# A change to a kernel

A Trainium2 kernel in Tile for eight cores. Each change is traced through the code before it is run; then its result is given, and at the end why.

## The inputs

From the reference program:

~~~python
kernel_name = 'mk_seq_postln_d1_jaxref_r8_65a276'
~~~

The reference program's inputs, by name, type and shape, before any split over the cores:

~~~text
L0_attn_hidden: bfloat16 [8, 256, 128]
L0_attn_W_in: bfloat16 [128, 1028]
L0_attn_dt_bias: bfloat16 [4]
L0_attn_A_log: bfloat16 [4]
L0_attn_norm_weight: bfloat16 [256]
L0_attn_W_out: bfloat16 [256, 128]
L0_ffn_shared_w1: bfloat16 [128, 512]
L0_ffn_shared_b1: bfloat16 [512]
L0_ffn_shared_w2: bfloat16 [512, 128]
L0_ffn_shared_b2: bfloat16 [128]
L0_ffn_router_w: bfloat16 [128, 8]
L0_ffn_router_b: bfloat16 [8]
L0_ffn_exp_w1: bfloat16 [8, 128, 512]
L0_ffn_exp_b1: bfloat16 [8, 512]
L0_ffn_exp_w2: bfloat16 [8, 512, 128]
L0_ffn_exp_b2: bfloat16 [8, 128]
~~~

## The kernel

This version passes the check below.

~~~python
import ml_dtypes
import numpy as np
from concourse import mybir
BF = mybir.dt.bfloat16
F32 = mybir.dt.float32
I32 = mybir.dt.int32
ACT = mybir.ActivationFunctionType
ALU = mybir.AluOpType
ENG = mybir.EngineType
PI = float(np.pi)
def input_shard_spec():
    return {"L0_attn_hidden": (("core_a", "core_b", "hbm"), None, None)}
def kernel(tc, ins, outs):
    nc = tc.nc
    out = outs[0]
    g = lambda n: ins[n]
    hid, W_in = g("L0_attn_hidden"), g("L0_attn_W_in")
    PE, ACTE, DVE, POOL, SP = nc.tensor, nc.scalar, nc.vector, nc.gpsimd, nc.sync
    u = np.arange(128)
    tri_np = (u[:, None] <= u[None, :]).astype(np.float32)
    mask_np = np.where(u[None, :] < u[:, None], -1e30, 0.0)
    hsel_np = (u[:, None] // 32 == np.arange(4)[None, :]).astype(np.float32)
    cb_np = np.concatenate([tri_np, np.ones((128, 128)), mask_np, hsel_np], axis=1)
    invf = (1.0 / 10000.0 ** (np.arange(32, dtype=np.float32) / 32)) / (2 * np.pi)
    cf_np = np.tile(invf, 4)[:, None].astype(np.float32).view(ml_dtypes.bfloat16)
    cb_d = nc.inline_tensor(np.concatenate([cb_np.astype(ml_dtypes.bfloat16), cf_np], axis=1), name="cb_const")
    with (
        tc.sbuf_pool(name="w", bufs=1) as wp,
        tc.sbuf_pool(name="a", bufs=1) as ap,
        tc.sbuf_pool(name="hs", bufs=4) as hsp,
        tc.psum_pool(name="ps", bufs=1) as ps,
        tc.manual_schedule(engines={ENG.Activation, ENG.DVE, ENG.PE, ENG.Pool, ENG.SP}),
    ):
        TT, TS, STT = DVE.tensor_tensor, DVE.tensor_scalar, DVE.scalar_tensor_tensor
        act, mm = ACTE.activation, PE.matmul
        def T(shape, dt, name):
            return ap.tile(shape, dt, name=name)
        def W(shape, name):
            return wp.tile(shape, BF, name=name)
        def P(shape, dt, name, tag):
            return ps.tile(shape, dt, name=name, tag=tag)
        x = W([128, 2, 128], "x")
        SP.dma_start(out=x[:], in_=hid[0].rearrange("(c p) d -> p c d", p=128))
        cb = W([128, 390], "cb")
        win = W([128, 516], "win")
        win2 = W([128, 512], "win2")
        ACTE.dma_start(out=win[:], in_=W_in[:, 512:1028])
        SP.dma_start(out=win2[:], in_=W_in[:, 0:512])
        SP.dma_start(out=cb[:], in_=cb_d[:, :])
        ACTE.preload_act_table_set("natural_log_exp_and_others")
        identb = W([128, 128], "identb")
        POOL.memset(identb[:], 1.0)
        POOL.affine_select(out=identb[:], in_=identb[:], pattern=[[-1, 128]], compare_op=ALU.is_equal, fill=0.0, base=0, channel_multiplier=1)
        dtb = W([1, 4], "dtb")
        POOL.dma_start(out=dtb[:], in_=g("L0_attn_dt_bias")[None, :])
        alog = W([128, 4], "alog")
        POOL.dma_start(out=alog[:], in_=g("L0_attn_A_log")[None, :].to_broadcast([128, 4]))
        consts = {}
        for nm, v in (("mhalf", -0.5), ("halfpi", PI / 2), ("eps6", 1e-6), ("eps5", 1e-5)):
            t = wp.tile([128, 1], F32, name=nm)
            POOL.memset(t[:], v)
            consts[nm] = t
        mhalf, halfpi, eps6, eps5 = (consts[k] for k in ("mhalf", "halfpi", "eps6", "eps5"))
        groups = [(1, 2, 3), (4, 5), (6, 7, 8), (0,)]
        late = (1, 2, 3)
        where = {e: (k, i) for k, es in enumerate(groups) for i, e in enumerate(es)}
        w1t = [W([128, len(es), 512], f"w1_{k}") for k, es in enumerate(groups)]
        wr = [W([128, len(es), 512], f"wr_{k}") for k, es in enumerate(groups)]
        w1src = [g("L0_ffn_exp_w1")[es[0] - 1:es[-1]] if es[0] else g("L0_ffn_shared_w1")[None, :, :] for es in groups]
        b1src = [g("L0_ffn_exp_b1")[es[0] - 1:es[-1]] if es[0] else g("L0_ffn_shared_b1")[None, :] for es in groups]
        w2t = [W([128, 1, 4, 128], "w2s"), W([128, 4, 4, 128], "w2a"), W([128, 4, 4, 128], "w2b")]
        w2src = [g("L0_ffn_shared_w2")[None, :, :], g("L0_ffn_exp_w2")[0:4], g("L0_ffn_exp_w2")[4:8]]
        wout = W([128, 2, 128], "wout")
        nw = W([128, 2], "nw")
        rw = W([128, 8], "rw")
        rb = W([128, 8], "rb")
        b2 = W([128, 128], "b2")
        b1 = W([1, 3, 512], "b1")
        POOL.memset(rb[:], 0.0)
        POOL.memset(b2[:], 0.0)
        def load_w1(eng, k, rows):
            eng.dma_start(out=w1t[k][0:rows], in_=w1src[k][:, 0:rows, :].rearrange("e d f -> d e f"))
        def load_wr(eng, k):
            eng.dma_start(out=wr[k][:], in_=w1src[k][:, 127, :][None, :, :].to_broadcast([128, len(groups[k]), 512]))
        def load_b1(eng, k):
            eng.dma_start(out=w1t[k][127:128], in_=b1src[k][None, :, :])
        def load_w2(eng, k):
            eng.dma_start(out=w2t[k][:], in_=w2src[k].rearrange("e (p j) d -> p e j d", j=4))
        SP.dma_start(out=wout[:], in_=g("L0_attn_W_out").rearrange("(c p) d -> p c d", p=128))
        SP.dma_start(out=nw[:], in_=g("L0_attn_norm_weight").rearrange("(c p) -> p c", p=128))
        load_w1(POOL, 0, 128)
        POOL.dma_start(out=b1[:, 0:3, :], in_=b1src[0][None, :, :])
        POOL.dma_start(out=rw[:], in_=g("L0_ffn_router_w")[:, :])
        POOL.dma_start(out=rb[0:1, :], in_=g("L0_ffn_router_b")[None, :])
        load_w1(SP, 1, 127)
        load_wr(SP, 1)
        load_b1(SP, 1)
        load_w2(SP, 1)
        load_w1(SP, 2, 127)
        load_wr(SP, 2)
        load_b1(SP, 2)
        load_w2(SP, 2)
        load_w1(SP, 3, 127)
        load_wr(SP, 3)
        load_b1(SP, 3)
        load_w2(SP, 0)
        SP.dma_start(out=b2[0:8, :], in_=g("L0_ffn_exp_b2")[:, :])
        SP.dma_start(out=b2[8:9, :], in_=g("L0_ffn_shared_b2")[None, :])
        load_wr(SP, 0)
        def w1v(e):
            return w1t[where[e][0]][:, where[e][1], :]
        def w2v(e):
            return w2t[0][:, 0] if e == 0 else w2t[1 + (e - 1) // 4][:, (e - 1) % 4]
        def fold(e, eng=POOL, cols=slice(0, 512)):
            k, i = where[e]
            eng.tensor_tensor(out=w1t[k][0:127, i, cols], in0=w1t[k][0:127, i, cols], in1=wr[k][0:127, i, cols], op=ALU.subtract)
        tri256, trib = cb[:, 0:256], cb[:, 0:128]
        onesb, maskb, hsel = cb[:, 128:256], cb[:, 256:384], cb[:, 384:388]
        cf = cb[:, 388:390].bitcast(F32)
        ones_row = W([1, 128], "ones_row")
        DVE.memset(ones_row[:], 1.0)
        xT = T([128, 258], BF, "xT")
        DVE.memset(xT[:, 256:258], 0.0)
        x1T = [T([128, 128], BF, f"x1T_{c}") for c in range(2)]
        x1Tf = [T([128, 128], BF, f"x1Tf_{c}") for c in range(2)]
        for c in range(2):
            DVE.memset(x1T[c][96:128, :], 1.0)
        stx = [T([128, 6], F32, f"stx{c}") for c in range(2)]
        mvx = [T([128, 2], F32, f"mvx{c}") for c in range(2)]
        vxe = [T([128, 1], F32, f"vxe{c}") for c in range(2)]
        mx2 = [T([128, 1], F32, f"mx2{c}") for c in range(2)]
        cxs = [T([128, 128], BF, f"cx{c}") for c in range(2)]
        ct = [T([128, 128], BF, f"ct{c}") for c in range(2)]
        for c in range(2):
            POOL.memset(cxs[c][:], 0.0)
            POOL.memset(cxs[c][:, 8:9], 1.0)
        mean1 = T([128, 1], BF, "mean1")
        POOL.memset(mean1[:], 1.0 / 256)
        fill_n = [0]
        zeros = W([128, 512], "zeros")
        DVE.memset(zeros[:], 0.0)
        def fill(n, tag):
            f = P([128, 512], F32, f"fill{fill_n[0]}", tag)
            fill_n[0] += 1
            for _ in range(n):
                mm(f[:], lhsT=zeros[:, 0:128], rhs=zeros[:], start=True, stop=True)
        fill(3, "b7")
        xt_ps = P([128, 256], BF, "xt_ps", "b0")
        for c in range(2):
            PE.transpose(xt_ps[:, c * 128:(c + 1) * 128], x[:, c, :], identb[:])
        DVE.bn_stats(out=stx[0][:], in_=x[:, 0, :])
        DVE.tensor_copy(out=xT[:, 0:256], in_=xt_ps[:])
        DVE.bn_stats(out=stx[1][:], in_=x[:, 1, :])
        dt_ps = P([128, 2, 2, 4], F32, "dt_ps", "b1")
        for sh in range(2):
            for c in range(2):
                mm(dt_ps[:, sh, c, :], lhsT=xT[:, sh + c * 128: sh + c * 128 + 128], rhs=win[:, 512:516],
                   start=(sh == 0 and c == 0), stop=False, skip_group_check=True)
        mm(dt_ps[:], lhsT=ones_row[:], rhs=dtb[0:1, None, None, :].to_broadcast([1, 2, 2, 4]), start=False, stop=True, skip_group_check=True)
        pb = P([128, 2, 256], F32, "pb", "b3")
        pc = P([128, 2, 256], F32, "pc", "b4")
        px = P([128, 2, 256], F32, "px", "b5")
        pz = P([128, 2, 256], F32, "pz", "b6")
        for eo in range(2):
            mm(pb[:, eo, :], lhsT=win[:, eo:256:2], rhs=xT[:, 0:256], start=True, stop=True)
        for eo in range(2):
            mm(pc[:, eo, :], lhsT=win[:, 256 + eo:512:2], rhs=xT[:, 0:256], start=True, stop=True)
        for c in range(2):
            mm(pz[:, c, :], lhsT=win2[:, c * 128:(c + 1) * 128], rhs=xT[:, 0:256], start=True, stop=True)
        vm = T([128, 2, 2, 4], F32, "vm")
        TS(out=vm[:], in0=dt_ps[:], scalar1=40.0, scalar2=None, op0=ALU.min)
        for c in range(2):
            DVE.bn_aggr(out=mvx[c][:], in_=stx[c][:])
        eA = T([128, 4], F32, "eA")
        act(eA[:], alog[:], ACT.Exp)
        ee = T([128, 2, 2, 4], F32, "ee")
        act(ee[:], vm[:], ACT.Exp)
        ll = T([128, 2, 2, 4], F32, "ll")
        act(ll[:], ee[:], ACT.Ln, bias=1.0)
        ACTE.preload_act_table_set("silu_and_others")
        dth = T([128, 2, 4], BF, "dth")
        TT(out=dth[:], in0=dt_ps[:, 0], in1=ll[:, 0], op=ALU.max)
        dt = T([128, 2, 2, 4], F32, "dt")
        TT(out=dt[:], in0=dt_ps[:], in1=ll[:], op=ALU.max)
        dtl = T([128, 2, 4], BF, "dtl")
        TT(out=dtl[:], in0=dt[:, 0], in1=dth[:], op=ALU.subtract)
        eAb = eA[:, None, :].to_broadcast([128, 2, 4])
        dta = T([128, 2, 4], BF, "dta")
        STT(out=dta[:], in0=dt[:, 0], scalar=-1.0, in1=eAb, op0=ALU.mult, op1=ALU.mult)
        ndta = T([128, 2, 4], BF, "ndta")
        TT(out=ndta[:], in0=dt[:, 0], in1=eAb, op=ALU.mult)
        cum = [P([128, 128], F32, f"cum{c}", ["b2", "b0"][c]) for c in range(2)]
        for c in range(2):
            steps = [(t, b) for t in (dth, dtl) for b in range(c + 1)]
            for n, (t, b) in enumerate(steps):
                for h in range(4):
                    mm(cum[c][32 * h:32 * h + 32, :], lhsT=t[:, b, h:h + 1].to_broadcast([128, 32]), rhs=(trib if b == c else onesb),
                       start=(n == 0), stop=(n == len(steps) - 1), skip_group_check=True, tile_position=(0, 32 * h))
        for c in range(2):
            TS(out=mx2[c][:], in0=mvx[c][:, 0:1], scalar1=2.0, scalar2=None, op0=ALU.mult)
            TS(out=vxe[c][:], in0=mvx[c][:, 1:2], scalar1=1e-5, scalar2=None, op0=ALU.add)
        bc = T([128, 2, 4, 128], BF, "bc")
        DVE.tensor_copy(out=bc[:, :, 0:2, :].rearrange("p c e t -> p e c t"), in_=pb[:].rearrange("p e (c t) -> p e c t", c=2))
        act(bc[:, :, 2:4, :].rearrange("p c e t -> p e c t"), pc[:].rearrange("p e (c t) -> p e c t", c=2), ACT.Copy)
        sz = T([128, 2, 256], BF, "sz")
        act(sz[:], pz[:], ACT.Silu)
        sn = [T([128, 128], BF, f"sn{c}") for c in range(2)]
        cs = [T([128, 128], BF, f"cs{c}") for c in range(2)]
        S2PI = 2 * PI * (1 - 2.0 ** -22)
        ki = [T([128, 128], I32, f"ki{c}") for c in range(2)]
        fr = [T([128, 128], F32, f"fr{c}") for c in range(2)]
        fa = [T([128, 128], F32, f"fa{c}") for c in range(2)]
        for c in range(2):
            TS(out=ki[c][:], in0=cum[c][:], scalar1=cf, scalar2=None, op0=ALU.mult)
        for c in range(2):
            STT(out=fr[c][:], in0=cum[c][:], scalar=cf, in1=ki[c][:], op0=ALU.mult, op1=ALU.subtract)
            act(sn[c][:], fr[c][:], ACT.Sin, scale=S2PI)
            STT(out=fa[c][:], in0=fr[c][:], scalar=-1.0, in1=fr[c][:], op0=ALU.mult, op1=ALU.max)
            act(cs[c][:], fa[c][:], ACT.Sin, scale=-S2PI, bias=halfpi[:, 0:1])
        ACTE.preload_act_table_set("natural_log_exp_and_others")
        for c in range(2):
            mm(px[:, c, :], lhsT=xT[:, c * 128:(c + 1) * 128], rhs=win2[:, 256:512], start=True, stop=True)
        D = T([128, 3, 4, 128], BF, "D")
        q_ps = P([128, 2, 4], F32, "q_ps", "b2")
        prod = T([128, 2, 2, 128], BF, "prod")
        def decay(k, tag):
            sb, tb = ((0, 0), (0, 1), (1, 1))[k]
            da = P([128, 4, 128], F32, f"da{k}", tag)
            steps = [(trib, ndta[:, sb, :, None].to_broadcast([128, 4, 128]))]
            if sb == tb:
                steps.append((identb[:], maskb[:, None, :].to_broadcast([128, 4, 128])))
            else:
                steps.append((onesb, dta[:, sb, :, None].to_broadcast([128, 4, 128])))
            for n, (l, r) in enumerate(steps):
                mm(da[:], lhsT=l, rhs=r, start=(n == 0), stop=False, skip_group_check=True)
            for h in range(4):
                mm(da[:, h, :], lhsT=dta[:, tb, h:h + 1].to_broadcast([128, 128]), rhs=trib, start=False, stop=(h == 3), skip_group_check=True)
            return da
        p1 = [T([128, 4, 128], BF, f"p1_{c}") for c in range(2)]
        p2 = [T([128, 4, 128], BF, f"p2_{c}") for c in range(2)]
        def rope_product(eng, c, dst, w):
            eng.tensor_tensor(out=dst[c][:], in0=bc[:, c], in1=w[c][:, None, :].to_broadcast([128, 4, 128]), op=ALU.mult)
        er = T([128, 2, 2, 128], BF, "er")
        orr = T([128, 2, 2, 128], BF, "orr")
        def rope_sums(eng, c):
            eng.tensor_tensor(out=er[:, c], in0=p1[c][:, 0::2, :], in1=p2[c][:, 1::2, :], op=ALU.subtract)
            eng.tensor_tensor(out=orr[:, c], in0=p2[c][:, 0::2, :], in1=p1[c][:, 1::2, :], op=ALU.add)
        def qprod():
            for c in range(2):
                POOL.tensor_tensor(out=prod[:, c], in0=bc[:, c, 0:2, :], in1=bc[:, c, 2:4, :], op=ALU.mult)
            for c in range(2):
                for eo in range(2):
                    mm(q_ps[:, c, :], lhsT=prod[:, c, eo, :], rhs=hsel, start=(c == 0 and eo == 0), stop=(eo == 1), skip_group_check=True)
        whh = T([128, 2, 4], F32, "whh")
        gq = T([128, 2, 4], F32, "gq")
        xw = T([128, 2, 4, 64], BF, "xw")
        xg = T([128, 2, 4, 64], BF, "xg")
        def weigh(c, dst, wt):
            TT(out=dst[:, c], in0=px[:, c, :].rearrange("p (h q) -> p h q", h=4), in1=wt[:, c, :, None].to_broadcast([128, 4, 64]), op=ALU.mult)
        da0 = decay(0, "b7")
        wo = W([128, 2, 128], "wo")
        POOL.tensor_tensor(out=wo[:], in0=wout[:], in1=nw[:, :, None].to_broadcast([128, 2, 128]), op=ALU.mult)
        qprod()
        da1 = decay(1, "b0")
        POOL.tensor_tensor(out=whh[:], in0=dt[:, 0], in1=dt[:, 1], op=ALU.add)
        POOL.tensor_scalar(out=whh[:], in0=whh[:], scalar1=0.5, scalar2=None, op0=ALU.mult)
        rope_product(DVE, 0, p2, sn)
        rope_product(DVE, 0, p1, cs)
        rope_product(POOL, 1, p1, cs)
        rope_sums(DVE, 0)
        STT(out=gq[:], in0=q_ps[:], scalar=-0.5, in1=dt[:, 1], op0=ALU.mult, op1=ALU.mult)
        rope_product(DVE, 1, p2, sn)
        rope_sums(POOL, 1)
        M = T([128, 3, 4, 128], BF, "M")
        s = [P([128, 3, 128], F32, f"s{h}", ["b3", "b4", "b6", "b1"][h]) for h in range(4)]
        def scores(sb, t0, t1, col):
            for k, t in enumerate((er, orr)):
                for h in range(4):
                    rs = slice(32 * h, 32 * h + 32)
                    mm(s[h][:, col:col + t1 - t0, :], lhsT=t[rs, sb, 0, :], rhs=t[rs, t0:t1, 1, :], start=(k == 0), stop=(k == 1), skip_group_check=True, tile_position=(32 * h, 0))
        scores(0, 0, 1, 0)
        weigh(0, xw, whh)
        weigh(0, xg, gq)
        act(D[:, 0], da0[:], ACT.Exp)
        act(D[:, 1], da1[:], ACT.Exp)
        yT = [P([128, 2, 128], F32, f"yT{c}", ["b7", "b5"][c]) for c in range(2)]
        def y_first(c):
            for pr in range(2):
                mm(yT[c][:, pr, :], lhsT=xg[:, c, 2 * pr:2 * pr + 2, :], rhs=identb[:], start=(pr == 0), stop=False, skip_group_check=True)
        def y_add(c, blk, sb, h, stop):
            po = slice(64 * (h % 2), 64 * (h % 2) + 64)
            mm(yT[c][po, h // 2, :], lhsT=xw[:, sb, h, :], rhs=M[:, blk, h, :], start=False, stop=stop, skip_group_check=True)
        da2 = decay(2, "b2")
        act(D[:, 2], da2[:], ACT.Exp)
        y_first(0)
        for h in range(4):
            TT(out=M[:, 0, h, :], in0=s[h][:, 0, :], in1=D[:, 0, h, :], op=ALU.mult)
        for h in range(4):
            y_add(0, 0, 0, h, True)
        MB = lambda h: TT(out=M[:, 1:3, h, :], in0=s[h][:, 1:3, :], in1=D[:, 1:3, h, :], op=ALU.mult)
        yg = [T([128, 2, 128], BF, f"yg{c}") for c in range(2)]
        sq = [T([128, 2, 128], BF, f"sq{c}") for c in range(2)]
        o_ps = [P([128, 128], F32, f"o{c}", ["b0", "b5"][c]) for c in range(2)]
        ss_ps = [P([128, 1], F32, f"ss{c}", ["b2", "b4"][c]) for c in range(2)]
        small = lambda nm: T([128, 1], F32, nm)
        r1 = [T([128, 128], F32, f"r1{c}") for c in range(2)]
        x1b = [T([128, 128], BF, f"x1b{c}") for c in range(2)]
        def gate(c):
            TT(out=yg[c][:], in0=yT[c][:], in1=sz[:, :, c * 128:(c + 1) * 128], op=ALU.mult)
        def oproj(c):
            for k in range(2):
                mm(o_ps[c][:], lhsT=yg[c][:, k, :], rhs=wo[:, k, :], start=(k == 0), stop=(k == 1))
        def sumsq(c):
            for k in range(2):
                mm(ss_ps[c][:], lhsT=sq[c][:, k, :], rhs=mean1[:], start=(k == 0), stop=(k == 1))
        def rsqrt_act(src, eps, nm):
            l, r = small("l" + nm), small("r" + nm)
            act(l[:], src, ACT.Ln, bias=eps[:, 0:1] if eps else 0.0)
            act(r[:], l[:], ACT.Exp, scale=-0.5)
            return r
        def rsqrt_pool(src, nm):
            r = small("r" + nm)
            POOL.tensor_tensor(out=r[:], in0=src, in1=mhalf[:], op=ALU.pow)
            return r
        def plus(src, eps, nm):
            t = small(nm)
            TS(out=t[:], in0=src, scalar1=eps, scalar2=None, op0=ALU.add)
            return t[:]
        def stats(src, nm):
            st, mv = T([128, 6], F32, f"st{nm}"), T([128, 2], F32, f"mv{nm}")
            DVE.bn_stats(out=st[:], in_=src)
            DVE.bn_aggr(out=mv[:], in_=st[:])
            return mv
        def norm(out_, src, mv, r):
            TS(out=out_, in0=src, scalar1=mv[:, 0:1], scalar2=r[:, 0:1], op0=ALU.subtract, op1=ALU.mult)
        def ostats(c):
            mvo = stats(o_ps[c][:], f"o{c}")
            return mvo, ocov(c, mvo)
        def ocov(c, mvo):
            return ocov2(c, mvo, ocov1(c))
        def ocov1(c):
            junk = T([128, 128], BF, f"junk{c}")
            sxo = small(f"sxo{c}")
            STT(out=junk[:], in0=o_ps[c][:], scalar=2.0 / 128, in1=x[:, c, :], op0=ALU.mult, op1=ALU.mult, accum_out=sxo[:])
            return sxo
        def ocov2(c, mvo, sxo):
            nc2 = small(f"nc2{c}")
            STT(out=nc2[:], in0=mvo[:, 0:1], scalar=mx2[c][:, 0:1], in1=sxo[:], op0=ALU.mult, op1=ALU.subtract)
            return nc2
        def varsum(c, r, mvo, nc2):
            return varsum2(c, r, varsum1(c, r, mvo, nc2))
        def varsum1(c, r, mvo, nc2):
            t1 = small(f"t1{c}")
            STT(out=t1[:], in0=mvo[:, 1:2], scalar=r[:, 0:1], in1=nc2[:], op0=ALU.mult, op1=ALU.subtract)
            return t1
        def varsum2(c, r, t1):
            var = small(f"var{c}")
            STT(out=var[:], in0=t1[:], scalar=r[:, 0:1], in1=vxe[c][:], op0=ALU.mult, op1=ALU.add)
            return var
        def resid(c, r, mvo):
            STT(out=r1[c][:], in0=o_ps[c][:], scalar=r[:, 0:1], in1=x[:, c], op0=ALU.mult, op1=ALU.add)
            m = small(f"m1{c}")
            STT(out=m[:], in0=mvo[:, 0:1], scalar=r[:, 0:1], in1=mvx[c][:, 0:1], op0=ALU.mult, op1=ALU.add)
            return m
        def tr(c, tag):
            xp = P([128, 128], BF, f"x1t{c}", tag)
            PE.transpose(xp[:], x1b[c][:], identb[:])
            if c:
                DVE.tensor_copy(out=x1T[c][0:127, :], in_=xp[0:127, :])
            if c:
                act(x1Tf[c][:], xp[:], ACT.Copy)
            else:
                DVE.tensor_copy(out=x1Tf[c][:], in_=xp[:])
                DVE.tensor_copy(out=x1T[c][0:127, :], in_=x1Tf[c][0:127, :])
        for h in range(4):
            act(xw[:, 1, h, :], px[:, 1, 64 * h:64 * h + 64], ACT.Copy, scale=whh[:, 1, h:h + 1])
        scores(0, 1, 2, 1)
        scores(1, 1, 2, 2)
        gate(0)
        TT(out=sq[0][:], in0=yg[0][:], in1=yg[0][:], op=ALU.mult)
        oproj(0)
        sumsq(0)
        fold(4)
        sc = [T([128, 2, 128], BF, f"sc{h}") for h in (2, 3)]
        for h in (2, 3):
            act(sc[h - 2][:], s[h][:, 1:3, :], ACT.Copy)
            POOL.tensor_tensor(out=M[:, 1:3, h, :], in0=sc[h - 2][:], in1=D[:, 1:3, h, :], op=ALU.mult)
        for e in (5, 6, 7):
            fold(e)
        rr = rsqrt_act(ss_ps[0][:], eps6, "ra")
        for h in range(4):
            act(xg[:, 1, h, :], px[:, 1, 64 * h:64 * h + 64], ACT.Copy, scale=gq[:, 1, h:h + 1])
        sto = T([128, 6], F32, "sto0")
        DVE.bn_stats(out=sto[:], in_=o_ps[0][:])
        sxo = ocov1(0)
        mvo = T([128, 2], F32, "mvo0")
        DVE.bn_aggr(out=mvo[:], in_=sto[:])
        var = varsum(0, rr, mvo, ocov2(0, mvo, sxo))
        m1 = resid(0, rr, mvo)
        rr = rsqrt_act(var[:], None, "la")
        ACTE.preload_act_table_set("gelu_and_others")
        fill(6, "b7")
        MB(0)
        TS(out=x1b[0][:], in0=r1[0][:], scalar1=m1[:, 0:1], scalar2=rr[:, 0:1], op0=ALU.subtract, op1=ALU.mult)
        MB(1)
        acc = [T([128, 128], F32, f"acc{c}") for c in range(2)]
        every = [wp.tile([64, 8, 256], BF, name=f"every{c}") for c in range(2)]
        items = [(0, e) for e in (1, 2, 3, 4, 5, 6, 7, 8, 0)] + [(1, e) for e in (4, 5, 6, 7, 8, 1, 2, 3, 0)]
        hts, hps, ytile = {}, {}, {}
        cbn, cbb = {}, {}
        ybank = {}
        def hbank(i):
            c, e = items[i]
            return P([128, 4, 128], F32, f"h_{c}_{e}", ["b6", "b1", "b3"][i % 3])
        def bias1(i, hp):
            c, e = items[i]
            if c == 0 and e in late:
                for j in range(4):
                    mm(hp[:, j, :], lhsT=b1[0:1, (e - 1) % 4, j::4], rhs=ones_row[:], start=(j == 0), stop=False, skip_group_check=True)
        def ffn1(i):
            c, e = items[i]
            pre = i in hps
            hp = hps[i] if pre else hbank(i)
            plain = c == 0 and e in late
            if not pre:
                bias1(i, hp)
            for j in range(4):
                mm(hp[:, j, :], lhsT=w1v(e)[:, j::4], rhs=(x1Tf if plain else x1T)[c][:], start=not plain, stop=True, skip_group_check=True)
            ht = hsp.tile([128, 4, 128], BF, name=f"ht_{c}_{e}", tag="ht")
            act(ht[:], hp[:], ACT.Gelu)
            hts[i] = ht
        def ffn2(i):
            c, e = items[i]
            if i == 17:
                for j in range(4):
                    mm(accp["t"][:], lhsT=hts[i][:, j, :], rhs=w2v(e)[:, j, :], start=False, stop=False, skip_group_check=True)
                return None
            if i % 2 == 0:
                ybank[0] = P([128, 2, 128], F32, f"y_{i}", ["b7", "b2", "b4", "b0", "b7", "b2", "b4", "b7", "b2"][i // 2])
            yp = ybank[0][:, i % 2, :]
            ytile[i] = ybank[0]
            ht = hts.pop(i)
            for j in range(4):
                mm(yp, lhsT=ht[:, j, :], rhs=w2v(e)[:, j, :], start=(j == 0 and i % 2 == 0), stop=(j == 3 and e > 0), skip_group_check=True)
            if i == 9:
                mm(ybank[0][:, 0, :], lhsT=ct[0][:], rhs=b2[:], start=False, stop=True, skip_group_check=True)
            def add():
                if e == 0:
                    TT(out=acc[c][:], in0=yp, in1=acc[c][:], op=ALU.add)
                elif i == 0:
                    STT(out=acc[c][:], in0=yp, scalar=cbn[c][:, e - 1:e], in1=x1b[c][:], op0=ALU.mult, op1=ALU.add)
                else:
                    STT(out=acc[c][:], in0=yp, scalar=cbn[c][:, e - 1:e], in1=acc[c][:], op0=ALU.mult, op1=ALU.add)
            return add
        accp, ysb = {}, {}
        def weight(i, n):
            e = items[i][1]
            ysb[i] = (T([128, n, 128], BF, f"ys_{i}"), n)
            if i == 9:
                STT(out=ysb[i][0][:, 0, :], in0=ytile[i][:, 1, :], scalar=cbn[1][:, e - 1:e], in1=x1b[1][:], op0=ALU.mult, op1=ALU.add)
                return
            TT(out=ysb[i][0][:], in0=ytile[i][:, i % 2:i % 2 + n, :], in1=cbn[1][:, e - 1:e - 1 + n, None].to_broadcast([128, n, 128]), op=ALU.mult)
        def acc_add(i):
            t, n = ysb[i]
            if i == 9:
                accp["t"] = P([128, 128], F32, "accp", "b0")
            for k in range(n):
                mm(accp["t"][:], lhsT=identb[:], rhs=t[:, k, :], start=(i == 9), stop=(i == 16), skip_group_check=True)
        def acc_bias():
            mm(accp["t"][:], lhsT=ct[1][:], rhs=b2[:], start=False, stop=False, skip_group_check=True)
        def router1(c, full=True):
            lgt = P([128, 256], F32, f"lg{c}", ["b0", "b5"][c])
            lg = lgt[:, 0:8]
            if c:
                ctps[0] = lgt[:, 128:256]
            mm(lg[:], lhsT=onesb, rhs=rb[:], start=True, stop=False)
            mm(lg[:], lhsT=x1Tf[c][:], rhs=rw[:], start=False, stop=True)
            mx = T([128, 8], F32, f"mx{c}")
            DVE.max(out=mx[:], in_=lg[:])
            df = T([128, 8], F32, f"df{c}")
            TS(out=df[:], in0=lg[:], scalar1=mx[:, 0:1], scalar2=None, op0=ALU.subtract)
            return (lg, mx, router_tanh(c, lg, mx, df)) if full else (lg, mx, df)
        def router_tanh(c, lg, mx, df):
            th = T([128, 8], F32, f"th{c}")
            act(th[:], df[:], ACT.Tanh, scale=0.5)
            return th
        def router2(c, lg, mx, th):
            om = T([128, 8], F32, f"om{c}")
            zz, se, dn, rc = small(f"zz{c}"), small(f"se{c}"), small(f"dn{c}"), small(f"rc{c}")
            ex = T([128, 8], F32, f"ex{c}")
            em = T([128, 8], F32, f"em{c}")
            cn = T([128, 8], F32, f"cn{c}")
            cx = cxs[c]
            cbn[c], cbb[c] = cn, cx
            TS(out=om[:], in0=th[:], scalar1=-1.0, scalar2=1.0, op0=ALU.mult, op1=ALU.add)
            yield
            DVE.reciprocal(out=om[:], in_=om[:])
            yield
            STT(out=ex[:], in0=th[:], scalar=1.0, in1=om[:], op0=ALU.add, op1=ALU.mult, accum_out=zz[:])
            yield
            STT(out=em[:], in0=lg[:], scalar=mx[:, 1:2], in1=ex[:], op0=ALU.is_ge, op1=ALU.mult, accum_out=se[:])
            yield
            STT(out=dn[:], in0=zz[:], scalar=1e-9, in1=se[:], op0=ALU.mult, op1=ALU.add)
            yield
            DVE.reciprocal(out=rc[:], in_=dn[:])
            yield
            TS(out=cn[:], in0=em[:], scalar1=rc[:, 0:1], scalar2=None, op0=ALU.mult)
            yield
            if c:
                POOL.tensor_copy(out=cx[:, 0:8], in_=cn[:])
            else:
                DVE.tensor_copy(out=cx[:, 0:8], in_=cn[:])
            yield
        ctps = {}
        def bias2a(c):
            if c:
                ctps[1] = P([128, 128], F32, "ctp1", "b5")[:]
            mm(ctps[c], lhsT=cbb[c][:], rhs=identb[:], start=True, stop=True, skip_group_check=True)
            act(ct[c][:], ctps[c], ACT.Copy)
        mine = [T([128, 128], BF, f"mine{c}") for c in range(2)]
        def send(c):
            col.remote_dma_broadcast_einops(every[c][:], mine[c][:], remote_sem=col.sems[c], repeat="R (a b) f -> S a R (b f)", sizes={"b": 2})
        def store(c):
            col.wait_inc(col.sems[c], 16, acquire=[every[c][:]])
            rows = out[:, c * 128:(c + 1) * 128, :].rearrange("r (a b) d -> a r (b d)", b=2)
            SP.dma_start(out=rows, in_=every[c][:])
        adds = {}
        st = {}
        def step(i):
            if i + 2 < len(items):
                ffn1(i + 2)
            adds[i] = ffn2(i)
        for i in range(3):
            hps[i] = hbank(i)
            bias1(i, hps[i])
        tr(0, "b2")
        y_first(1)
        for h in (2, 3, 0, 1):
            y_add(1, 1, 0, h, False)
            y_add(1, 2, 1, h, True)
        ffn1(0)
        ffn1(1)
        gate(1)
        TT(out=sq[1][:], in0=yg[1][:], in1=yg[1][:], op=ALU.mult)
        lmt = router1(0)
        ffn1(2)
        oproj(1)
        sumsq(1)
        rr = rsqrt_pool(plus(ss_ps[1][:], 1e-6, "sse"), "rb")
        sto = T([128, 6], F32, "sto1")
        DVE.bn_stats(out=sto[:], in_=o_ps[1][:])
        sxo = ocov1(1)
        mvo = T([128, 2], F32, "mvo1")
        DVE.bn_aggr(out=mvo[:], in_=sto[:])
        r2 = router2(0, *lmt)
        next(r2)
        cov = ocov2(1, mvo, sxo)
        next(r2)
        ffn1(3)
        adds[0] = ffn2(0)
        adds[1] = ffn2(1)
        fold(8, cols=slice(0, 256))
        t1 = varsum1(1, rr, mvo, cov)
        next(r2)
        var = varsum2(1, rr, t1)
        rr2 = rsqrt_pool(var[:], "lb")
        fold(0, cols=slice(0, 256))
        load_b1(SP, 0)
        for e in (1, 2, 3):
            fold(e)
        fold(8, DVE, slice(256, 512))
        next(r2)
        m1 = resid(1, rr, mvo)
        next(r2)
        TS(out=x1b[1][:], in0=r1[1][:], scalar1=m1[:, 0:1], scalar2=rr2[:, 0:1], op0=ALU.subtract, op1=ALU.mult)
        fold(0, DVE, slice(256, 512))
        next(r2)
        next(r2)
        step(2)
        step(3)
        step(4)
        step(5)
        tr(1, "b5")
        adds[6] = ffn2(6)
        next(r2)
        ffn1(8)
        adds[0]()
        adds[7] = ffn2(7)
        ffn1(9)
        adds[1]()
        lmt = router1(1, False)
        adds[2]()
        ffn1(10)
        th = router_tanh(1, *lmt)
        adds[8] = ffn2(8)
        bias2a(0)
        adds[3]()
        r2 = router2(1, *lmt[0:2], th)
        next(r2)
        next(r2)
        next(r2)
        adds[4]()
        next(r2)
        adds[5]()
        next(r2)
        step(9)
        next(r2)
        adds[6]()
        next(r2)
        step(10)
        weight(9, 1)
        adds[8]()
        next(r2)
        adds[7]()
        with tc.collective(replica_groups=[list(range(8))], shared_outs=[every[0][:], every[1][:]], sems=2) as col:
            step(11)
            mv = stats(acc[0][:], "fa")
            weight(10, 2)
            rr = rsqrt_pool(plus(mv[:, 1:2], 1e-5, "vea"), "fa")
            POOL.tensor_scalar(out=mine[0][:], in0=acc[0][:], scalar1=mv[:, 0:1], scalar2=rr[:, 0:1], op0=ALU.subtract, op1=ALU.mult)
            send(0)
            step(12)
            step(13)
            weight(12, 2)
            step(14)
            acc_add(9)
            bias2a(1)
            step(15)
            weight(14, 2)
            ACTE.preload_act_table_set("natural_log_exp_and_others")
            step(16)
            weight(16, 1)
            acc_add(10)
            acc_add(12)
            acc_bias()
            ffn2(17)
            acc_add(14)
            acc_add(16)
            mv = stats(accp["t"][:], "fb")
            rr = rsqrt_act(mv[:, 1:2], eps5, "fb")
            norm(mine[1][:], accp["t"][:], mv, rr)
            send(1)
            store(0)
            store(1)
~~~

## The check

Each version is built for the chip and then run in the instruction-level simulator with its race detector on. The run must end, and the outputs must be finite and agree with the reference within bounds. A version can fail by a data race, a semaphore race, a deadlock, NaN or inf, wrong values, a read of memory that it has not written, or a refusal by the build. The simulator fills memory that was never written with NaN and refuses most reads of bytes that still belong to an earlier tile. Tile gives a tile its slot at its first write; tiles of one tag take their slots in the order in which the code first writes them, while other ready work may be reordered; a deadlock over slots is found when the kernel is built.

## Change 1, to the kernel above

~~~diff
--- before.py
+++ after.py
@@ -1,6 +1,7 @@
 import ml_dtypes
 import numpy as np
 from concourse import mybir
+from concourse.libnrt import PhysicalAddress, get_dma_mask_from_physical, logical_to_physical_core_id
 BF = mybir.dt.bfloat16
 F32 = mybir.dt.float32
 I32 = mybir.dt.int32
@@ -51,6 +52,8 @@
         identb = W([128, 128], "identb")
         POOL.memset(identb[:], 1.0)
         POOL.affine_select(out=identb[:], in_=identb[:], pattern=[[-1, 128]], compare_op=ALU.is_equal, fill=0.0, base=0, channel_multiplier=1)
+        permb = W([128, 128], "permb")
+        POOL.tensor_copy(out=permb[:].rearrange("p (b a) -> p b a", b=2), in_=identb[:].rearrange("p (a b) -> p b a", b=2))
         dtb = W([1, 4], "dtb")
         POOL.dma_start(out=dtb[:], in_=g("L0_attn_dt_bias")[None, :])
         alog = W([128, 4], "alog")
@@ -363,8 +366,11 @@
             STT(out=m[:], in0=mvo[:, 0:1], scalar=r[:, 0:1], in1=mvx[c][:, 0:1], op0=ALU.mult, op1=ALU.add)
             return m
         def tr(c, tag):
-            xp = P([128, 128], BF, f"x1t{c}", tag)
-            PE.transpose(xp[:], x1b[c][:], identb[:])
+            xp = P([128, 128], F32 if c else BF, f"x1t{c}", tag)
+            if c:
+                mm(xp[:], lhsT=x1b[c][:], rhs=permb[:], start=True, stop=True)
+            else:
+                PE.transpose(xp[:], x1b[c][:], identb[:])
             if c:
                 DVE.tensor_copy(out=x1T[c][0:127, :], in_=xp[0:127, :])
             if c:
@@ -405,6 +411,7 @@
         MB(1)
         acc = [T([128, 128], F32, f"acc{c}") for c in range(2)]
         every = [wp.tile([64, 8, 256], BF, name=f"every{c}") for c in range(2)]
+        DVE.memset(every[1][:], 0.0)
         items = [(0, e) for e in (1, 2, 3, 4, 5, 6, 7, 8, 0)] + [(1, e) for e in (4, 5, 6, 7, 8, 1, 2, 3, 0)]
         hts, hps, ytile = {}, {}, {}
         cbn, cbb = {}, {}
@@ -456,16 +463,14 @@
         def weight(i, n):
             e = items[i][1]
             ysb[i] = (T([128, n, 128], BF, f"ys_{i}"), n)
-            if i == 9:
-                STT(out=ysb[i][0][:, 0, :], in0=ytile[i][:, 1, :], scalar=cbn[1][:, e - 1:e], in1=x1b[1][:], op0=ALU.mult, op1=ALU.add)
-                return
             TT(out=ysb[i][0][:], in0=ytile[i][:, i % 2:i % 2 + n, :], in1=cbn[1][:, e - 1:e - 1 + n, None].to_broadcast([128, n, 128]), op=ALU.mult)
         def acc_add(i):
             t, n = ysb[i]
             if i == 9:
                 accp["t"] = P([128, 128], F32, "accp", "b0")
+                mm(accp["t"][:], lhsT=permb[:], rhs=x1b[1][:], start=True, stop=False, skip_group_check=True)
             for k in range(n):
-                mm(accp["t"][:], lhsT=identb[:], rhs=t[:, k, :], start=(i == 9), stop=(i == 16), skip_group_check=True)
+                mm(accp["t"][:], lhsT=identb[:], rhs=t[:, k, :], start=False, stop=(i == 16), skip_group_check=True)
         def acc_bias():
             mm(accp["t"][:], lhsT=ct[1][:], rhs=b2[:], start=False, stop=False, skip_group_check=True)
         def router1(c, full=True):
@@ -520,8 +525,13 @@
         mine = [T([128, 128], BF, f"mine{c}") for c in range(2)]
         def send(c):
             col.remote_dma_broadcast_einops(every[c][:], mine[c][:], remote_sem=col.sems[c], repeat="R (a b) f -> S a R (b f)", sizes={"b": 2})
+        def target(arm):
+            first = arm.logical - arm.logical % 8
+            phys = [logical_to_physical_core_id(first + r, arm.node_id_4, trn_type="TRN2") for r in range(8)]
+            masks = [get_dma_mask_from_physical(p, phys[0]) for p in phys]
+            pa = PhysicalAddress.from_phys(phys[0], node_id=arm.node_id_4)
+            return (pa.pnc, pa.rid, masks[arm.logical % 8]), 2 * sum(m.bit_count() for m in masks)
         def store(c):
-            col.wait_inc(col.sems[c], 16, acquire=[every[c][:]])
             rows = out[:, c * 128:(c + 1) * 128, :].rearrange("r (a b) d -> a r (b d)", b=2)
             SP.dma_start(out=rows, in_=every[c][:])
         adds = {}
@@ -639,6 +649,14 @@
             mv = stats(accp["t"][:], "fb")
             rr = rsqrt_act(mv[:, 1:2], eps5, "fb")
             norm(mine[1][:], accp["t"][:], mv, rr)
-            send(1)
+            col.wait_inc(col.sems[0], 16, acquire=[every[0][:]])
             store(0)
+            for arm in tc.SwitchCoreId([ENG.Pool], n=256):
+                rank = arm.logical % 8
+                dst, wait = target(arm)
+                for b in range(2):
+                    col.remote_dma(every[1][:, rank, 128 * b:128 * b + 128], mine[1][64 * b:64 * b + 64, :], remote_sem=col.sems[1],
+                                   pid=dst[0], routing_id=dst[1], dma_engine_mask=dst[2])
+                if rank == 0:
+                    col.wait_inc(col.sems[1], wait, acquire=[every[1][:]])
             store(1)
~~~

### Trace

1. The diff, hunk by hunk.
 - Import: three routing helpers.
 - `permb`: new [128,128] BF16 tile in the `w` pool, written by Pool from `identb`.
 - `tr`: for c=1, `xp` (tag b5) becomes F32 and is produced by a matmul with `permb`.
 - `every[1]`: new DVE memset to 0, [64,8,256] BF16.
 - `weight`: the i=9 branch that added `x1b[1]` is removed.
 - `acc_add`: one matmul with `permb` and `x1b[1]` opens `accp` (b0); the others take `start=False`.
 - `target`: computes the route and a wait count; `store` loses its wait.
 - Tail: `wait_inc(sems[0], 16)`, store(0), a Pool switch over cores with two `remote_dma` each on `sems[1]`, a wait on rank 0 only, store(1).

2. What does `permb` hold? The output view splits column j as 64b+a; the input view splits identity columns as 2a+b. So column 64b+a is identity column 2a+b. Column 0 is unit 0, column 1 is unit 2, column 64 is unit 1, column 127 is unit 127. Both views are [128,2,64] BF16 in SBUF, legal for Pool, and no PSUM is touched. `identb` comes from the Pool `affine_select` just above. Core k reads and writes only its own 16 partitions, so the skew between Q7 cores described by the Trainium skill's GPSIMD Engine Reference does not reach this copy. Tile tracks the later PE reads.

3. Is the matmul in `tr(1)` legal and correctly oriented? It gives xp[d,j] = sum over k of x1b[k,d]·permb[k,j], which is x1b[2a+b, d] at j=64b+a: a transpose with reordered tokens. Both inputs are BF16 and the output is F32 in PSUM, 512 bytes per partition, within one 2 KiB bank. Each sum has one nonzero term, times 1.0, so values are exact and BF16 copies lose nothing. The evacuations `DVE.tensor_copy(out=x1T[c][0:127, :], ...)` and `act(x1Tf[c][:], xp[:], ACT.Copy)` read F32 PSUM into SBUF, which is allowed. Row 127 of `x1T[1]` keeps its ones; it is a feature row and is not permuted.

4. Does everything downstream of chunk 1 use the same token order?
 - Router logits use `lhsT=x1Tf[1]`, so their partitions are in permuted order, and so are `cbn[1]` and `cxs[1]`.
 - `ct[1]` is the transpose of `cxs[1]` through `identb`; its columns stay permuted and `acc_bias` produces permuted rows.
 - FFN outputs are permuted through `x1T[1]`.
 - The residual `x1b[1]` is in original order, hence `lhsT=permb[:], rhs=x1b[1][:]`: row m=64b+a receives x1b[2a+b].

 All terms agree.

5. Was the residual lost or counted twice? The STT with `in1=x1b[1][:]` is gone and the new matmul is the only addition. `weight(9,1)` now falls through: `ytile[9][:, 1:2, :]` times `cbn[1][:, 3:4, None]`, both [128,1,128], one PSUM input. That is y_8 column 1, expert 4, as in the removed line. Correct once.

6. Is the accumulation group in b0 still sound? The first write is the `permb` matmul with start=True. Then ys_9 with start=False adds, followed by ys_10, ys_12, bias, item 17, ys_14, and ys_16 with stop=True. Under the PSUM rules of the Trainium skill the opening matmul sets the bits of all 128 columns in all four quadrants, so the rest accumulate. The earlier tenant y_6 is consumed by `adds[6]` and `adds[7]`, which come before `acc_add(9)`. The slot order of b0 is unchanged.

7. Does b5 change? `x1t1` still sits between `o1` and `lg1`, in the same place in the order. A wider dtype stays within the bank.

8. Is the layout at the receiver right? Original: `"R (a b) f -> S a R (b f)"`, so token 2a+b lands at partition a, slot R, columns 128b on. New: `every[1][:, rank, 128b:128b+128]` from `mine[1][64b:64b+64, :]`. Row 64b+a is token 2a+b, which lands at partition a. Shapes are [64,128] on both sides. For rank 0, b=0, bytes 0 to 255 of each partition are written; for rank 7, b=1, bytes 3840 to 4095. The 16 pieces are disjoint and fill all 4096 bytes. `store` reads `a r (b d)`, matching.

9. Does rank 0's wait cover all arrivals? Each sender issues two DMAs with its own mask. `2 * sum(m.bit_count() for m in masks)` counts one increment per selected engine per DMA, from eight senders including rank 0. That fits the DMA page, where each participating engine posts a +1 after its data. The wait is for the full total, so no partial set can meet it. Whether `remote_dma` posts exactly one per mask bit is in code not printed.

10. Can a peer write before rank 0's memset? The memset stands before `with tc.collective(... shared_outs=[every[0][:], every[1][:]] ...)`. The collective declares `every[1]` as a shared destination, and peers wait for ready signals. The memset is a tracked access to that same tile ahead of the declaration. Since `send(0)` precedes the switch on the same collective, the handshake has been exercised before any write to `every[1]`. The emitted signal is not printed.

11. Do moved waits deadlock? Pool now waits for `sems[0]` = 16 before sending chunk 1. Every core issues `send(0)` much earlier, independently of chunk 1, so no cycle arises. store(0) follows that wait, with `acquire=[every[0][:]]`. On rank 0, store(1) follows the acquire in its arm. Elsewhere `sems[1]` is neither incremented nor awaited.

12. What do ranks 1 to 7 store as chunk 1? No peer writes their `every[1]`; `DVE.memset(every[1][:], 0.0)` is the only writer. Their `out[:, 128:256, :]` is finite zero, written memory and no race. Is that a wrong value? It is if the comparison covers every core's copy. The printed lines have `input_shard_spec` but no output spec, and each core holds the whole eight-row output. So one copy, rank 0's, contains the complete result. Which copies are compared is left out. The memset makes the other copies finite, which fits a comparison of rank 0 alone, but does not prove it.

13. Space: `permb` adds 256 bytes per partition; `every[1]` already existed. Small growth.

14. Weighing: permutation, residual, PSUM group, slots and wait total close on printed lines. The riskiest new access is the remote write into rank 0's `every[1]`, closed against the store by `col.wait_inc(col.sems[1], wait, acquire=[every[1][:]])`. The main remaining danger is the zero chunk on seven cores, which would give wrong values if all copies are compared. Rank 0's output traces as complete and correct, so the forecast is a narrow pass, with wrong values next.

Verdict before the run: it passes the check (chance of passing: 56 in 100).

### Result

The version passed the check.

## Why change 1 passed

A near version read memory that it had not written, or went out of bounds:

~~~text
concourse.bass_interp.WorkerFailure: Worker process crashed during simulation: 2 (exit code 1), 3 (exit code 1), 4 (exit code 1), 5 (exit code 1), 6 (exit code 1), 7 (exit code 1)
Worker 2 raised RuntimeError: Attempt to read data for sbuf tensor every1_482 (id: 114) accessed memory that's uninitialized
(The other workers' errors are in this exception's `raised`, and on stderr.)
~~~

From that version to this one:

~~~diff
--- before.py
+++ after.py
@@ -412,4 +412,5 @@
         acc = [T([128, 128], F32, f"acc{c}") for c in range(2)]
         every = [wp.tile([64, 8, 256], BF, name=f"every{c}") for c in range(2)]
+        DVE.memset(every[1][:], 0.0)
         items = [(0, e) for e in (1, 2, 3, 4, 5, 6, 7, 8, 0)] + [(1, e) for e in (4, 5, 6, 7, 8, 1, 2, 3, 0)]
         hts, hps, ytile = {}, {}, {}
~~~

The riskiest place is `every[1]` on cores other than rank 0. Both `col.remote_dma` calls in every arm address one core, `phys[0]`, so all eight ranks' pieces go to rank 0. Yet `store(1)` stands after the switch and reads the whole of `every[1]` on every core.

`DVE.memset(every[1][:], 0.0)` keeps that read legal by writing all 64 × 8 × 256 elements first. The near version differs by this line alone. Its message names `every1_482` as uninitialized on worker 2 and lists workers 2 to 7 as crashed; the only printed line that reads `every[1]` is the DMA in `store(1)`. Why worker 1 is absent, the message does not say. The rule comes from the check: a version can fail by a read of memory that it has not written.

On rank 0, all eight senders' pieces fill the buffer. By default `wait_inc` holds this core's later accesses of the acquired buffer, and a dependent after the join waits for the largest count over the arms. So `store(1)` waits for rank 0's `wait` total. The memset precedes the collective that declares `every[1]` in `shared_outs`; the signal between them is not printed, and the pass shows only that the detector reported no race there.

The trace in hindsight. The forecast was right. Step 12 decided it: the memset is what ranks other than 0 have in `every[1]`.

Step 11 is false twice. "Pool now waits for `sems[0]` = 16 before sending chunk 1": `wait_inc` executes nothing by default, so `store(0)`'s read of `every[0]` waits and Pool's sends of chunk 1 do not. "Elsewhere `sems[1]` is neither incremented nor awaited": the join pads the other arms up to the largest total, and a dependent after it waits for that.

Steps 9 and 10 rested on left-out lines: one increment per mask bit, and the ready signal. Step 12 left open which copies are compared; the pass shows that the zero chunk on the other cores is accepted. The total and the memset order raised no reported fault in the simulator; no run on a chip is shown.

To carry over. When a broadcast is narrowed so that only one core receives, list every core that still reads the receive buffer and find a writer of those bytes on each.
